# Two-layer graph neural network with typed edges and gated node update

A Trainium2 kernel in raw Bass, and a series of changes to it. Each change is traced through the code, then its result is given.

Each engine runs its own instruction stream, and the streams are ordered only by named semaphores such as `c_nrm`, `exp1` and `st_q`. A prologue normalizes `x`, builds `h0_tab`, and has `dve_scan` test, among other bounds, whether the destinations of each block of edges fit a window of `WIN` nodes from that block's base. An input that meets them all runs the `f0` and `f1` functions, which visit each edge group once; any other input runs `l0` and `l1`, which sweep every window of nodes. Layer 0 gathers rows of `h0_tab`, sums them by destination and stores the tables `p_tab`, `q_tab`, `h_tab` and `c_tab`. Layer 1 gathers rows of `p_tab`, loads windows of `q_tab` into `qwin`, expands them with one-hot matrices, sums the messages into `accs` and ends with a gated update stored to `out`.

## The inputs

The reference program's inputs, by name, type and shape:

~~~text
x: float32 [6250, 128]
src: int32 [106250]
dst: int32 [106250]
edge_type_4: int32 [106250]
edge_weight: float32 [106250]
L0_gnn_W: float32 [128, 128]
L0_gnn_b: float32 [128]
L1_gnn_W1: float32 [4, 256, 128]
L1_gnn_b1: float32 [4, 128]
L1_gnn_W2: float32 [4, 128, 128]
L1_gnn_b2: float32 [4, 128]
L1_gnn_W_ih: float32 [384, 128]
L1_gnn_W_hh: float32 [384, 128]
L1_gnn_b_ih: float32 [384]
L1_gnn_b_hh: float32 [384]
~~~

## The kernel

This version passes the check below. Parts that the changes do not touch are left out, as marked.

~~~python
from contextlib import ExitStack
import numpy as np
import concourse.bass as bass
from concourse import mybir
from concourse.alu_op_type import AluOpType as ALU
F32 = mybir.dt.float32
BF16 = mybir.dt.bfloat16
I32 = mybir.dt.int32
ACT = mybir.ActivationFunctionType
AX = mybir.AxisListType.X
P = 128
WIN = 32
GT = 4
PR = 2
GP = GT // PR
NG = 4
UT = GT * NG
CW = 125
LAG = 3
FAR = 1.0e6
EPS = 1e-5
MAGIC = 12582912.0
def gnn_program(nc, x, src, dst, etype, eweight, W0, b0, W1, b1, W2, b2, Wih, Whh, bih, bhh, out):
    N, D = x.shape
    E = src.shape[0]
    T = W1.shape[0]
    KEYS = WIN * T
    NCH = N // CW
    NTILE = -(-E // P)
    NB = -(-NTILE // UT)
    NT = NB * UT
    NBLK = 4
    PB = NT // PR // NBLK
    NCOL = NT + UT
    NW = -(-N // WIN)
    NPAD = NW * WIN
    LASTB = NPAD - WIN
    PIECES = ((0, 16), (16, 32), (32, NCH))
    NPC = len(PIECES)
    assert NBLK * PB * PR == NT and PB <= P
    assert D == P and KEYS == P and NCH * CW == N and CW <= P
    h0_tab = nc.dram_tensor("h0_tab", [N, D], F32).ap()
    p_tab = nc.dram_tensor("p_tab", [N, T * D], F32).ap()
    q_tab = nc.dram_tensor("q_tab", [NPAD, T * D], F32).ap()
    h_tab = nc.dram_tensor("h_tab", [NCH * P, CW], F32).ap()
    c_tab = nc.dram_tensor("c_tab", [NCH * T, CW], F32).ap()
    base_tab = nc.dram_tensor("base_tab", [PB * (NBLK + 1)], I32).ap()
    p_rows = p_tab.rearrange("n (t d) -> (n t) d", t=T)
    q_rows = q_tab.rearrange("n (t d) -> (n t) d", t=T)
    with ExitStack() as ctx:
        def sb(name, shape, dt=F32):
            return ctx.enter_context(nc.sbuf_tensor(name, shape, dt))
        def sem(name):
            return ctx.enter_context(nc.semaphore(name))
# ... lines 55 to 59 left out
        def tmp(n, dt=F32):
            t = accs[0:PB, A0 + n * ECOL:A0 + (n + 1) * ECOL]
            return (t if dt == F32 else t.bitcast(dt)).rearrange("p (g e) -> p g e", g=NBLK)
        ECOL = NBLK * PR * P
# ... lines 64 to 99 left out
        G = sb("G", [P, NG, GT, D])
# ... lines 101 to 126 left out
        LIN = NCH * D
        x_rows = accs[0:CW, 0:LIN].rearrange("p (c d) -> p c d", d=D)
        TG = [(c, min(4, NCH - c)) for c in range(0, NCH, 4)]
        hot_rows = hot[:, :, :, :].rearrange("p a b k -> p a (b k)")
        def table_rows(k):
            m = accs[0:CW, LIN + k * 4 * D:LIN + (k + 1) * 4 * D] if k < len(TG) - 1 else G[0:CW, 0, :, :].rearrange("p t d -> p (t d)")
            return m[:, 0:TG[k][1] * D].rearrange("p (c d) -> p c d", d=D)
# ... lines 134 to 136 left out
        HALVES = (slice(0, 112), slice(112, CW))
        cntb = sb("cntb", [T + 1, 2, CW])
        g_cnt = cntb[:, 0, :]
        NGRP = NT // GT
        R0, R1 = 11, 12
        FW = D + T
        HR = 8
        NOCT = NT // (NBLK * PR)
        GO = NGRP // NOCT
# ... lines 146 to 149 left out
        def slot0(k):
            return accs[:, F0 + k * GT * FW:F0 + (k + 1) * GT * FW].rearrange("p (t f) -> p t f", f=FW)
        def ones_of(k):
            return accs[:, k * GT * CW:(k + 1) * GT * CW].rearrange("p (t n) -> p t n", n=CW)
        def slot1(k):
            if k < NG:
                return G[:, k]
            if k < 2 * NG:
                return edge0[:, (k - NG) * GT * D:(k - NG + 1) * GT * D].rearrange("p (t d) -> p t d", d=D)
            if k < 2 * NG + 2:
                return g_more[:, k - 2 * NG]
            whole = (nodehot, nodew)[k - 2 * NG - 2][:, :, :, :].rearrange("p a b n -> p (a b n)")
            return whole.rearrange("p (t d) -> p t d", d=D)
        stf = st[:, :, :].rearrange("p a b -> p (a b)")
        gru = stf[:, 0:5 * CW].rearrange("p (a b) -> p a b", a=5)
        o_st = stf[:, 2 * T * D:2 * T * D + D]
        pb = [ctx.enter_context(nc.psum_tensor(f"bank{i}", [P, 512], F32)) for i in range(8)]
        s = {n: sem("s_" + n) for n in (
            "dst_in src_in typ_in w_in w0_in w0_set bias_in wload w12_in pads const qpad zero wT sets "
            "step scan flagsum oct rows_out masks prep baseout basein "
            "rel_go pstep floats rel_in keys_in preT preC wrap x_again "
            "stats0 sqrt0 norm0_a norm0_d norm0_p zeroed xs_pad tab tab_t tab_c tab_m tab_e "
            "idx0 dv0 hot0 out0 acc0 "
            "idx1 hot1 tr1 tc1 exp1 sum1 relu1 out1 acc1 "
            "swept0 swept1 shift "
            "mid_d mid_a mid_p st_c st_h st_p st_q upd_d upd_a upd_p upd_ld upd_st "
            "iota_set c_var c_sqrt c_nrm c_hT c_h1 c_p c_pe c_q c_qe c_zero "
            "u_agg u_aggc u_gate u_rz u_pre u_tanh u_new u_out u_add").split()}
        s_x = [sem(f"s_x{i}") for i in range(NPC)]
        s_g0 = [sem(f"s_gather0_{q}") for q in range(R0)]
        s_g1 = [sem(f"s_gather1_{q}") for q in range(R1)]
        s_ld = [sem(f"s_ld{q}") for q in range(2)]
        s_q = [sem(f"s_qwin{q}") for q in range(NG)]
        class Steps:
            def __init__(self, key, names, ahead=1):
                self.sem, self.names, self.m, self.ahead = s[key], names.split(), len(names.split()), ahead
            def start(self, eng):
                eng.sem_inc(self.sem, self.ahead * self.m)
            def at(self, name, c, back=0):
                return c * self.m + ((self.ahead - back) * self.m + self.names.index(name) + 1)
            def wait(self, eng, name, c, back=0):
                eng.wait_ge(self.sem, self.at(name, c, back))
            def done(self, ins):
                ins.then_inc(self.sem, 1)
        MD = Steps("mid_d", "x1 stats mean eps inv twice half rstd h q")
        MA = Steps("mid_a", "sums cnt x1 sqrt hT p zero")
        MP = Steps("mid_p", "agg hT p q")
        UD = Steps("upd_d", "rh pre diff zdiff new out")
        UA = Steps("upd_a", "agg r z n")
        UP = Steps("upd_p", "agg gates outT")
        RING = NG
        def apart(eng):
            eng.nop(nofuse=True)
        OCT = NBLK * PR * P
        n_full = E // OCT
        n_tail = E % OCT
        LR = 96
        assert 0 < n_tail and n_full == PB - 1 and LR < n_full
        def bcast(ap, n):
            return ap.unsqueeze(2).to_broadcast([ap.shape[0], ap.shape[1], n])
        def mid(ap, n):
            return ap.unsqueeze(1).to_broadcast([ap.shape[0], n, ap.shape[1]])
        def load_edges(eng, ap, to, pads, ev):
            flat = to.rearrange("p g e -> p (g e)")
            eng.dma_start(flat[0:LR, :], ap[0:LR * OCT].rearrange("(p e) -> p e", e=OCT)).then_inc(s[ev], 16)
            eng.wait_ge(s["pads"], pads)
            eng.dma_start(flat[LR:n_full, :], ap[LR * OCT:n_full * OCT].rearrange("(p e) -> p e", e=OCT)).then_inc(s[ev], 16)
            eng.dma_start(flat[n_full:PB, 0:n_tail], ap[E - n_tail:E].rearrange("(a e) -> a e", a=1)).then_inc(s[ev], 16)
        EDGES_IN = 3 * 16
        EDGE_BANK = (4, 6, 4, 6, 4, 6)
        iota_p = pb[1][:, 0:P]
        SUM_BANK = (0, 2, 3, 6)
        WLOADS = 4 * 16
# ... lines 223 to 249 left out
        def act_prologue(eng):
            eng.dma_start(w_raw[:, 0, :], W0).then_inc(s["w0_in"], 16)
            eng.dma_start(b0bc[:, :], b0.rearrange("(a d) -> a d", a=1).to_broadcast([P, D])).then_inc(s["bias_in"], 16)
            eng.dma_start(b1r[:, :], b1.rearrange("(a t) d -> a (t d)", a=1).to_broadcast([P, T * D])).then_inc(s["bias_in"], 16)
            eng.wait_ge(s["const"], 5)
            def ld(to, ap):
                eng.dma_start(to, ap).then_inc(s["wload"], 16)
# ... lines 257 to 261 left out
        def act_w0(eng):
            eng.wait_ge(s["w0_in"], 17)
            eng.activation(w0t[:, :], pb[2][:, 0:D], ACT.Copy).then_inc(s["w0_set"], 1)
        def act_weights(eng):
            eng.wait_ge(s["wT"], 1)
            eng.activation(wih[:, :, :].rearrange("p k d -> p (k d)"), pb[0][:, 0:3 * D], ACT.Copy)
            eng.activation(whh[:, :, :].rearrange("p k d -> p (k d)"), pb[3][:, 0:3 * D], ACT.Copy)
            eng.activation(bg[:, :], pb[3][:, 384:390], ACT.Copy).then_inc(s["sets"], 1)
        def act_turned(eng, ks):
            for k in ks:
# ... lines 272 to 276 left out
        def act_float(eng, k, a, a_i):
            eng.wait_ge(s[k], EDGES_IN)
            eng.activation(a, a_i, ACT.Copy).then_inc(s["floats"], 1)
        def act_root(eng, b):
            cols = slice(*PIECES[b])
            eng.wait_ge(s["stats0"], 3 * b + 1)
            eng.activation(sd0[:, cols], var0[:, cols], ACT.Sqrt).then_inc(s["sqrt0"], 1)
        def act_edges(eng, arrays):
            for n in arrays:
# ... lines 286 to 289 left out
                HK = NBLK * PR // 2
# ... lines 291 to 295 left out
        def act_wrap(eng, to, copied):
            eng.wait_ge(s["preC"], copied)
            eng.activation(to[:, NT:], to[:, 0:UT], ACT.Copy).then_inc(s["wrap"], 1)
        def pe_prologue(eng):
            eng.wait_ge(s["const"], 3)
# ... lines 301 to 355 left out
        def pool_prologue(eng):
            eng.memset(ones[:, :], 1.0).then_inc(s["const"], 1)
            eng.wait_ge(s["const"], 1)
            eng.affine_select(out=ident[:, :], in_=ones[:, :], compare_op=ALU.is_equal, fill=0.0, base=0,
                              pattern=[[-1, P]], channel_multiplier=1).then_inc(s["const"], 1)
            eng.iota(iota[:, :], [[1, KEYS]], base=0, channel_multiplier=0,
                     allow_small_or_imprecise_dtypes=True).then_inc(s["const"], 1)
            eng.iota(part[:, :], [[0, 1]], base=0, channel_multiplier=1, allow_small_or_imprecise_dtypes=True)
            eng.iota(tile_no[:, :], [[PR, NBLK]], base=0, channel_multiplier=PR * NBLK,
                     allow_small_or_imprecise_dtypes=True).then_inc(s["const"], 1)
            eng.memset(nought[:, :], 0.0)
            eng.memset(tiny[:, 0:1], 1.0).then_inc(s["const"], 1)
            eng.memset(zrows, 0.0).then_inc(s["qpad"], 1)
        def pool_edges(eng):
            eng.memset(xs[:, :, D:D + T], 0.0)
            eng.memset(xs[:, NCH, 0:D], 0.0).then_inc(s["xs_pad"], 1)
        in_order = [0]
        def seq(eng, ins):
            in_order[0] += 1
            ins.then_inc(s["step"], 1)
            eng.wait_ge(s["step"], in_order[0])
        def dve_pads(eng):
            eng.memset(dst_i[LR:PB, :, :], int(FAR)).then_inc(s["pads"], 1)
            eng.memset(src_i[LR:PB, :, :], 0).then_inc(s["pads"], 1)
            eng.memset(typ_i[LR:PB, :, :], 0).then_inc(s["pads"], 1)
            eng.memset(w_a[LR:PB, :, :], 0.0).then_inc(s["pads"], 1)
        def dve_scan(eng):
            eng.wait_ge(s["const"], 4)
            eng.wait_ge(s["dst_in"], EDGES_IN)
            eng.tensor_scalar(cap_a, dst_i, float(N - 1), None, ALU.min)
            eng.tensor_reduce(low[:, :], dst_i, AX, ALU.min)
            eng.tensor_copy(oct_f[:, 0:1], dst_i[:, 0, 0:1])
            eng.tensor_scalar(late[:, :], tile_no[:, :], CW / UT, -float(CW * (LAG - 1)) + 0.25, ALU.mult, ALU.add)
            seq(eng, eng.tensor_scalar(base_f[:, :], dst_i[:, :, 0], float(LASTB), None, ALU.min))
            eng.tensor_reduce(top[:, :], cap_a, AX, ALU.max)
            eng.tensor_scalar(oct_f[:, 1:2], oct_f[:, 0:1], 1.0 / CW, 0.5 / CW - 0.5, ALU.mult, ALU.add)
            seq(eng, eng.tensor_scalar(late[:, :], late[:, :], float(LASTB), None, ALU.min))
            eng.tensor_tensor(bad[:, 0, :], base_f[:, :], late[:, :], ALU.is_lt)
            eng.tensor_tensor(bad[:, 1, :], low[:, :], base_f[:, :], ALU.is_lt)
            eng.tensor_scalar(bad[:, 3, :], top[:, :], oct_f[:, 0:1], float(CW) - 0.5, ALU.subtract, ALU.is_gt)
            eng.tensor_scalar(bad[:, 4, :], low[:, :], oct_f[:, 0:1], None, ALU.is_lt)
            eng.tensor_scalar(oct_f[:, 1:2], oct_f[:, 1:2], MAGIC, None, ALU.add)
            seq(eng, eng.tensor_tensor(top[:, :], top[:, :], base_f[:, :], ALU.subtract))
            eng.tensor_scalar(oct_f[:, 1:2], oct_f[:, 1:2], -MAGIC, None, ALU.add)
            seq(eng, eng.tensor_scalar(bad[:, 2, :], top[:, :], float(WIN) - 0.5, None, ALU.is_gt))
            eng.tensor_reduce(badp[0:PB, 0:1], bad[:, :, :], mybir.AxisListType.XY, ALU.max).then_inc(s["scan"], 1)
        def dve_octets(eng):
            seq(eng, eng.tensor_scalar(oct_f[:, 2:3], oct_f[:, 1:2], float(CW), None, ALU.mult))
            seq(eng, eng.tensor_tensor(oct_f[:, 3:4], oct_f[:, 0:1], oct_f[:, 2:3], ALU.subtract))
            eng.tensor_scalar(oct_d[:, :], ident[0:PB, 0:PB], oct_f[:, 3:4], None, ALU.mult).then_inc(s["oct"], 1)
        def dve_flag(eng):
            eng.wait_ge(s["flagsum"], 1)
            seq(eng, eng.tensor_scalar(badp[:, 0:1], pb[4][:, 0:1], 0.5, None, ALU.is_gt))
            eng.tensor_copy(flag_i[:, :], badp[0:1, 0:1]).then_inc(s["prep"], 1)
            eng.tensor_scalar(badp[:, 1:2], badp[:, 0:1], -1.0, 1.0, ALU.mult, ALU.add).then_inc(s["prep"], 1)
            eng.wait_ge(s["prep"], 2)
            eng.tensor_scalar(base_f[:, :], base_f[:, :], badp[0:PB, 1:2], None, ALU.mult).then_inc(s["prep"], 1)
            seq(eng, eng.tensor_scalar(oct_f[:, 1:3], oct_f[:, 1:3], badp[0:PB, 1:2], None, ALU.mult))
            eng.tensor_copy(base_i[:, NBLK:NBLK + 1], oct_f[:, 1:2]).then_inc(s["prep"], 1)
            eng.wait_ge(s["prep"], 3)
            eng.tensor_copy(base_i[:, 0:NBLK], base_f[:, :]).then_inc(s["prep"], 1)
            eng.tensor_scalar(oct_f[:, 3:4], badp[0:PB, 1:2], float(CW), None, ALU.mult).then_inc(s["rel_go"], 1)
        def dve_masks(eng):
            eng.wait_ge(s["rows_out"], 1)
            eng.tensor_scalar(from_t, pb[5][0:CW, 0:PB], part[0:CW, :], None, ALU.is_le)
            eng.tensor_scalar(next_t, pb[5][0:CW, 0:PB], part[0:CW, :], None, ALU.is_gt).then_inc(s["masks"], 1)
        pool_order = [0]
        def pool_seq(eng, ins):
            pool_order[0] += 1
            ins.then_inc(s["pstep"], 1)
            eng.wait_ge(s["pstep"], pool_order[0])
        def pool_rel(eng):
            eng.wait_ge(s["rel_go"], 1)
            dst_o, rel_o, key_o = (a.rearrange("p g e -> p (g e)") for a in (dst_i, rel_a, key_a))
            pool_seq(eng, eng.tensor_scalar(rel_o, dst_o, oct_f[:, 2:3], None, ALU.subtract))
            pool_seq(eng, eng.tensor_scalar(key_o, rel_o, float(CW) - 0.5, oct_f[:, 3:4], ALU.is_gt, ALU.mult))
            eng.tensor_tensor(rel_o, rel_o, key_o, ALU.subtract).then_inc(s["rel_in"], 1)
        def dve_keys(eng):
            eng.wait_ge(s["rel_in"], 1)
            eng.wait_ge(s["floats"], 2)
            eng.scalar_tensor_tensor(src4_a, src_a, float(T), typ_a, ALU.mult, ALU.add).then_inc(s["keys_in"], 1)
            seq(eng, eng.tensor_tensor(cap_a, dst_i, bcast(base_f[:, :], PR * P), ALU.subtract))
            eng.scalar_tensor_tensor(key_a, cap_a, float(T), typ_a, ALU.mult, ALU.add).then_inc(s["keys_in"], 1)
        def dve_gate_bias(eng):
            eng.wait_ge(s["sets"], 1)
            eng.tensor_tensor(brz[:, :], bg[:, 0:2], bg[:, 3:5], ALU.add)
# ... lines 442 to 460 left out
        def ln_act(eng, S, D_, c):
            D_.wait(eng, "eps", c)
            S.done(eng.activation(sd[0:CW, :], mv[0:CW, 1:2], ACT.Sqrt))
        def shares(b):
            c0, c1 = PIECES[b]
            n = c1 - c0
            return range(c0, c0 + n * 7 // 16), range(c0 + n * 7 // 16, c0 + n * 11 // 16), range(c0 + n * 11 // 16, c1)
        def dve_stats(eng, b):
            eng.wait_ge(s_x[b], 32)
            for c in range(*PIECES[b]):
                ins = eng.bn_stats(xstats[:, c, :], x_rows[:, c, :])
            seq(eng, ins)
# ... lines 473 to 492 left out
        def act_normalize(eng, b):
            eng.wait_ge(s["stats0"], 3 * b + 3)
            for c in shares(b)[0]:
                ins = eng.activation(x_rows[:, c, :], x_rows[:, c, :], ACT.Relu, bias=shift0[:, c:c + 1], scale=sd0[:, c:c + 1])
            ins.then_inc(s["norm0_a"], 1)
        def scaled(eng, b, share):
            eng.wait_ge(s["stats0"], 3 * b + 3)
            for c in share:
                ins = eng.tensor_scalar(x_rows[:, c, :], x_rows[:, c, :], sd0[:, c:c + 1], shift0[:, c:c + 1],
                                        ALU.mult, ALU.add)
            return ins
        def dve_normalize(eng, b):
            scaled(eng, b, shares(b)[1]).then_inc(s["norm0_d"], 1)
        def pool_normalize(eng, b):
            scaled(eng, b, shares(b)[2]).then_inc(s["norm0_p"], 1)
# ... lines 508 to 514 left out
        def h0_stored(eng):
            eng.wait_ge(s["tab"], 32 * len(TG))
        def sp_store_h0(eng):
            for k, (c, n) in enumerate(TG):
                eng.wait_ge(s["tab_e"], k + 1)
                for h in HALVES:
                    eng.dma_start(h0_lin[h, c:c + n, :], table_rows(k)[h]).then_inc(s["tab"], 16)
        X_AGAIN = 2 * NPC * 16
        def layer(eng, step, chunk, sweep_start=None, sweep_end=None):
            def body(j, n, w, last=False):
                for q in range(NG):
                    step(j, n, q, w, NG - q if last else NG)
# ... lines 527 to 547 left out
        def grp(name, g, back=0):
            return s[name], g.gi + (RING + 1 - back)
        def pairs_in(eng, key, g, back=0, p=0):
            eng.wait_ge(s[key], g.pair + (RING * GP - back * GP + p))
        def bases(eng, pair, many, top=LASTB):
            _, v = nc.values_load_multi_w_load_instructions(
                base_row[0:1, pair:pair + many], engines=[eng.engine], min_val=0, max_val=top,
                skip_runtime_bounds_check_because="they were clamped to this range")
            return v
        def first_rownos(eng, layer_no, table, ev):
            eng.tensor_copy(rowno[:, layer_no, :], table[:, 0:UT]).then_inc(s[ev], NG)
        def next_rownos(eng, layer_no, table, ev, g):
            eng.tensor_copy(rowno[:, layer_no, g.slot * GT:(g.slot + 1) * GT],
                            table[:, bass.ds(g.col + UT, GT)]).then_inc(s[ev], 1)
        def sums_in(eng, key, pairs):
            eng.wait_ge(s[key], pairs + RING * GP)
        def l0_pool(eng):
# ... lines 565 to 573 left out
            def step(j, n, q, w, left):
# ... lines 575 to 577 left out
                for t in range(GT):
                    k = g.slot * GT + t
                    eng.indirect_dma_start(G[:, g.slot, t, :], None, h0_tab,
                                           bass.IndirectOffsetOnAxis(rowno[:, 0, k:k + 1], 0)).then_inc(s_g0[g.slot], 16)
            layer(eng, step, lambda c, pairs, k: None, sweep_end=sweep_end)
        def l0_dve(eng):
# ... lines 584 to 600 left out
            AHEAD = 2
            def step(j, n, q, w, left):
# ... lines 603 to 608 left out
                for p in range(GP):
# ... lines 610 to 613 left out
                    a = cnt[:, bass.ds(b, WIN)]
                    eng.tensor_tensor(a, o[0:T + 1, 256 + p * WIN:256 + (p + 1) * WIN], a, ALU.add).then_inc(s["acc0"], 1)
            def sweep_start(n, w):
                for a in range(AHEAD):
                    hots(Group(0, n, 0, a))
            def sweep_end(w):
                eng.wait_ge(s["hot0"], (w + 1) * (NB * NG) + RING)
                eng.tensor_scalar(rel_t[:, :], rel_t[:, :], float(-WIN), None, ALU.add).then_inc(s["shift"], 1)
                eng.wait_ge(s["shift"], w + 1)
            def chunk(c, pairs, k):
# ... lines 624 to 637 left out
        def l0_act(eng):
            h0_stored(eng)
            eng.wait_ge(s["preT"], 6)
            eng.activation(accs[:, A0:], nought[:, :].to_broadcast([P, NPAD * T - A0]), ACT.Copy).then_inc(s["zeroed"], 1)
            MA.start(eng)
            def chunk(c, pairs, k):
# ... lines 644 to 687 left out
            def sweep_end(w):
                eng.wait_ge(s["swept0"], w + 1)
# ... lines 690 to 708 left out
            def store(kind, to, ap):
                eng.dma_start(to, ap).then_inc(s["st_" + kind], 16)
# ... lines 711 to 724 left out
        ALL_STORED = 16 + 16 * NCH
        def l1_pool(eng):
# ... lines 727 to 734 left out
            R = NW * NB * NG
            eng.wait_ge(s["out0"], R + RING)
            def step(j, n, q, w, left):
# ... lines 738 to 741 left out
                for t in range(GT):
                    k = g.slot * GT + t
                    eng.indirect_dma_start(G[:, g.slot, t, :], None, p_rows,
                                           bass.IndirectOffsetOnAxis(rowno[:, 1, k:k + 1], 0)).then_inc(s_g1[g.slot], 16)
            layer(eng, step, lambda c, pairs, k: None, sweep_end=sweep_end)
        def l1_sp(eng):
            for k in ("st_p", "st_q", "st_h", "st_c"):
                eng.wait_ge(s[k], ALL_STORED)
            def chunk(c, pairs, k):
                if k == 0:
                    UD.wait(eng, "diff", c, 1)
                    eng.dma_start(h1s[:, :], h_tab[bass.ds(c * P, P), :]).then_inc(s["upd_ld"], 16)
                    eng.dma_start(g_cnt[0:T, :], c_tab[bass.ds(c * T, T), :]).then_inc(s["upd_ld"], 16)
                if k == NG - 1:
                    UD.wait(eng, "out", c)
                    eng.dma_start(out[bass.ds(c * CW, CW), :], o_st[0:CW, :]).then_inc(s["upd_st"], 16)
            AHEAD = NG // 2
            def windows(g, w):
                eng.wait_ge(*grp("exp1", g, NG))
                for p in range(GP):
                    b = w * WIN
                    eng.dma_start(qwin[:, g.slot, p, :], q_rows[bass.ds(b * T, KEYS), :]).then_inc(s_q[g.slot], 16)
            def step(j, n, q, w, left):
                if AHEAD < left:
                    windows(Group(j, n, q, AHEAD), w)
            def sweep_start(n, w):
                for a in range(AHEAD):
                    windows(Group(0, n, 0, a), w)
            layer(eng, step, chunk, sweep_start)
            eng.wait_ge(s["upd_st"], 16 * NCH + 16)
        def l1_dve(eng):
# ... lines 773 to 781 left out
            def hots(g):
                eng.wait_ge(*grp("out1", g, NG))
                eng.tensor_tensor(hot[:, g.slot], mid(iota[:, :], GT), bcast(key_t[:, bass.ds(g.col, GT)], KEYS),
                                  ALU.is_equal).then_inc(s["hot1"], 1)
# ... lines 786 to 792 left out
            def step(j, n, q, w, left):
# ... lines 794 to 799 left out
                for p in range(GP):
                    pairs_in(eng, "acc1", g, p=p)
                    a = accs[:, bass.ds(w * WIN * T, KEYS)]
                    eng.tensor_tensor(a, pb[4 + g.two][:, p * KEYS:(p + 1) * KEYS], a, ALU.add).then_inc(s["acc1"], 1)
            def sweep_start(n, w):
                for a in range(3):
                    hots(Group(0, n, 0, a))
                total(Group(0, n, 0))
            def sweep_end(w):
                eng.wait_ge(s["hot1"], (w + 1) * (NB * NG) + RING)
                eng.tensor_scalar(key_t[:, :], key_t[:, :], float(-KEYS), None, ALU.add).then_inc(s["shift"], 1)
                eng.wait_ge(s["shift"], w + (1 + NW))
                eng.wait_ge(s["swept1"], w + 1)
# ... lines 813 to 831 left out
        def l1_act(eng):
# ... lines 833 to 836 left out
            def hot_copy(g):
                eng.wait_ge(*grp("tr1", g))
                eng.wait_ge(*grp("exp1", g, 2))
                eng.activation(hotT[:, g.two, :], pb[g.two][:, :], ACT.Copy).then_inc(s["tc1"], 1)
            def relu(g):
                eng.wait_ge(*grp("sum1", g))
                eng.activation(rows[:, g.two], rows[:, g.two], ACT.Relu).then_inc(s["relu1"], 1)
            def step(j, n, q, w, left):
                if 1 < left:
                    relu(Group(j, n, q, 1))
                if 3 < left:
                    hot_copy(Group(j, n, q, 3))
            def sweep_start(n, w):
                hot_copy(Group(0, n, 0))
                hot_copy(Group(0, n, 0, 1))
                relu(Group(0, n, 0))
                hot_copy(Group(0, n, 0, 2))
# ... lines 854 to 868 left out
        def l1_pe(eng):
# ... lines 870 to 872 left out
            R = NW * NT // PR
# ... lines 874 to 876 left out
            def turn(g):
                eng.wait_ge(*grp("hot1", g))
                eng.wait_ge(*grp("tc1", g, 2))
                for t in range(GT):
                    ins = eng.transpose(pb[g.two][:, t * P:(t + 1) * P], hot[:, g.slot, t, :], ident[:, :])
                ins.then_inc(s["tr1"], 1)
            def expand(g):
                eng.wait_ge(*grp("tc1", g))
                eng.wait_ge(s_q[g.slot], g.loaded)
                eng.wait_ge(*grp("sum1", g, 2))
                for t in range(GT):
# ... lines 888 to 898 left out
            def step(j, n, q, w, left):
                if 1 < left:
                    expand(Group(j, n, q, 1))
                sums(Group(j, n, q))
                if 3 < left:
                    turn(Group(j, n, q, 3))
            def sweep_start(n, w):
                turn(Group(0, n, 0))
                turn(Group(0, n, 0, 1))
                expand(Group(0, n, 0))
                turn(Group(0, n, 0, 2))
# ... lines 910 to 934 left out
        def ready(c):
            return NG * (c + LAG)
        def chunk_at(g, after):
            c, r = divmod(g - after, NG)
            c -= LAG
            return c if r == 0 and 0 <= c < NCH else None
        STEPS0 = NGRP + 17
        STEPS1 = NGRP + 6
        def f0_pool(eng):
# ... lines 944 to 946 left out
            for g in range(NGRP):
                if g >= R0:
                    eng.wait_ge(s["out0"], g - R0 + 1)
                for t in range(GT):
                    k = g * GT + t
                    eng.indirect_dma_start(slot0(g % R0)[:, t, 0:D], None, h0_tab,
                                           bass.IndirectOffsetOnAxis(src_t[:, k:k + 1], 0)).then_inc(s_g0[g % R0], 16)
        D_STATS, A_ROOT, D_NRM, P_TURN, A_HID, P_P, P_Q, A_P, D_Q = 1, 1, 6, 7, 7, 12, 13, 12, 15
        SEEN0, WEIGHED0 = 6, 4
        def f0_dve(eng):
            eng.wait_ge(s["preC"], 4)
            eng.wait_ge(s["tab_c"], len(TG))
            eng.wait_ge(s["xs_pad"], 1)
            eng.tensor_copy(iota_p, iota[:, :]).then_inc(s["iota_set"], 1)
            eng.wait_ge(s["iota_set"], 1)
            h0_stored(eng)
            def hots(g):
                cols, G0 = slice(g * GT, (g + 1) * GT), slot0(g % R0)
                if g >= HR:
                    eng.wait_ge(s["out0"], g - HR + 1)
                eng.tensor_tensor(G0[:, :, D:FW], mid(iota_p[:, 0:T], GT), bcast(typ_t[:, cols], T), ALU.is_equal)
                eng.tensor_tensor(ones_of(g % HR), mid(iota_p[:, 0:CW], GT), bcast(rel_t[:, cols], CW),
                                  ALU.is_equal).then_inc(s["hot0"], 1)
            def variance(c):
                xc, mean_var, var = xs[0:CW, c, 0:D], mv2[0:CW, c % 2, :], mv2[0:CW, c % 2, 1:2]
                eng.wait_ge(s["acc0"], ready(c) // GO)
                if c >= 2:
                    eng.wait_ge(s["c_nrm"], c - 1)
                seq(eng, eng.bn_stats(stats[0:CW, 0, :], xc))
                seq(eng, eng.bn_aggr(mean_var, stats[0:CW, 0, :]))
                eng.tensor_scalar(var, var, EPS, None, ALU.add).then_inc(s["c_var"], 1)
            def normalize(c):
                xc, sq, r = xs[0:CW, c, 0:D], sd2[0:CW, c % 2, :], rs[0:CW, :]
                mean, var = mv2[0:CW, c % 2, 0:1], mv2[0:CW, c % 2, 1:2]
                eng.wait_ge(s["c_var"], c + 1)
                eng.wait_ge(s["c_sqrt"], c + 1)
                if c:
                    eng.wait_ge(s["c_nrm"], c)
                seq(eng, eng.reciprocal(r, sq))
                seq(eng, eng.scalar_tensor_tensor(sq, r, var, sq, ALU.mult, ALU.add))
                seq(eng, eng.reciprocal(r, sq))
                if c:
                    eng.wait_ge(s["c_hT"], c)
                eng.tensor_scalar(st[0:CW, 0, P:2 * P], xc, mean, r, ALU.subtract, ALU.mult).then_inc(s["c_nrm"], 1)
            def q_out(c):
                eng.wait_ge(s["c_q"], c + 1)
                eng.wait_ge(s["st_q"], c * 16 + 16)
                eng.tensor_tensor(st[0:CW, 2, :], pb[5][0:CW, :], b1r[0:CW, :], ALU.add).then_inc(s["c_qe"], 1)
            def gather_sums(o, b):
                eng.wait_ge(s["out0"], (o + 1) * GO)
                if o:
                    eng.wait_ge(s["acc0"], o)
                else:
                    eng.wait_ge(s["x_again"], X_AGAIN)
                got = pb[SUM_BANK[o % 4]][0:CW, 0:FW]
                for n, m in ((0, from_t), (1, next_t)):
                    a = xs[0:CW, bass.ds(b + n, 1), :].rearrange("p a f -> p (a f)")
                    ins = eng.scalar_tensor_tensor(a, got, m[:, o:o + 1], a, ALU.mult, ALU.add)
                ins.then_inc(s["acc0"], 1)
# ... lines 1006 to 1019 left out
        def f0_act(eng):
            h0_stored(eng)
            eng.wait_ge(s["preT"], 6)
            ZW = -(-(NPAD * T - A0) // NCH)
            def zero(ap):
                eng.activation(ap, nought[0:ap.shape[0], :].to_broadcast([ap.shape[0], ap.shape[1]]), ACT.Copy).then_inc(s["zeroed"], 1)
            def weigh(g):
                G0 = slot0(g % R0)
                eng.wait_ge(s_g0[g % R0], 16 * GT * (g // R0 + 1))
                for t in range(GT):
                    ins = eng.activation(G0[:, t, 0:D], G0[:, t, 0:D], ACT.Copy, scale=w_t[:, g * GT + t:g * GT + t + 1])
                ins.then_inc(s["dv0"], 1)
            def root(c):
                eng.wait_ge(s["c_var"], c + 1)
                if c >= 2:
                    eng.wait_ge(s["c_nrm"], c - 1)
                eng.activation(sd2[0:CW, c % 2, :], mv2[0:CW, c % 2, 1:2], ACT.Sqrt).then_inc(s["c_sqrt"], 1)
            def hidden(c):
                eng.wait_ge(s["c_hT"], c + 1)
                if c >= 2:
                    eng.wait_ge(s["c_q"], c - 1)
                eng.wait_ge(s["st_h"], max(c, 1) * 16)
                eng.wait_ge(s["st_c"], max(c, 1) * 16)
                eng.activation(h1b[:, c % 2, :], pb[4][:, 0:CW], ACT.Relu, scale=2.0)
                eng.activation(cntb[0:T, c % 2, :], pb[4][0:T, 128:128 + CW], ACT.Copy).then_inc(s["c_h1"], 1)
            def p_out(c):
                eng.wait_ge(s["c_p"], c + 1)
                eng.wait_ge(s["st_p"], c * 16 + 16)
                eng.activation(st[0:CW, 1, :], pb[7][0:CW, :], ACT.Copy).then_inc(s["c_pe"], 1)
            def clear(c):
                part_c = accs[:, A0 + c * ZW:min(A0 + (c + 1) * ZW, NPAD * T)]
                eng.activation(part_c, nought[:, :].to_broadcast([P, part_c.shape[1]]), ACT.Copy).then_inc(s["c_zero"], 1)
            for g in range(-WEIGHED0, STEPS0):
                if g + WEIGHED0 < NGRP:
                    weigh(g + WEIGHED0)
                if (c := chunk_at(g, A_HID)) is not None:
                    hidden(c)
                if (c := chunk_at(g, A_ROOT)) is not None:
                    root(c)
                if (c := chunk_at(g, A_P)) is not None:
                    p_out(c)
                    clear(c)
                if g == 0:
                    zero(accs[:, HR * GT * CW:LIN])
                    zero(accs[:, F0 + R0 * GT * FW:A0])
            eng.wait_ge(s["out0"], NGRP)
            zero(accs[:, 0:HR * GT * CW])
            for k in range(R0):
                zero(accs[:, F0 + k * GT * FW:F0 + (k + 1) * GT * FW])
        def f0_pe(eng):
            eng.wait_ge(s["preC"], 6)
# ... lines 1071 to 1083 left out
            def turned(c):
                eng.wait_ge(s["c_nrm"], c + 1)
                if c:
                    eng.wait_ge(s["c_h1"], c)
                eng.transpose(pb[4][:, 0:CW], st[0:CW, 0, P:2 * P], ident[0:CW, 0:CW])
                eng.transpose(pb[4][0:T, 128:128 + CW], xs[0:CW, c, D:FW], ident[0:CW, 0:CW]).then_inc(s["c_hT"], 1)
            def p_rows_of(c):
                eng.wait_ge(s["c_h1"], c + 1)
                if c:
                    eng.wait_ge(s["c_pe"], c)
                eng.matmul(pb[7][0:CW, :], h1b[:, c % 2, :], w1a[:, :, :].rearrange("f t g -> f (t g)"),
                           start=True, stop=True).then_inc(s["c_p"], 1)
            def q_rows_of(c):
                eng.wait_ge(s["c_h1"], c + 1)
                if c:
                    eng.wait_ge(s["c_qe"], c)
                eng.matmul(pb[5][0:CW, :], h1b[:, c % 2, :], w1b[:, :, :].rearrange("f t g -> f (t g)"),
                           start=True, stop=True).then_inc(s["c_q"], 1)
            for g in range(STEPS0):
                if g < NGRP:
# ... lines 1104 to 1110 left out
        def f0_sp(eng):
            for c in range(NCH):
                eng.wait_ge(s["c_h1"], c + 1)
                eng.wait_ge(s["st_c"], c * 16 + 16)
                eng.wait_ge(s["st_h"], c * 16 + 16)
                eng.dma_start(c_tab[c * T:(c + 1) * T, :], cntb[0:T, c % 2, :]).then_inc(s["st_c"], 16)
                eng.dma_start(h_tab[c * P:(c + 1) * P, :], h1b[:, c % 2, :]).then_inc(s["st_h"], 16)
                eng.wait_ge(s["c_pe"], c + 1)
                for h in (HALVES if c == NCH - 1 else (slice(0, CW),)):
                    eng.dma_start(p_tab[c * CW + h.start:c * CW + h.stop, :], st[h, 1, :]).then_inc(s["st_p"], 16)
                eng.wait_ge(s["c_qe"], c + 1)
                eng.dma_start(q_tab[c * CW:(c + 1) * CW, :], st[0:CW, 2, :]).then_inc(s["st_q"], 16)
        def f1_pool(eng):
            eng.wait_ge(s["out0"], NGRP)
            eng.wait_ge(s["preC"], 5)
            eng.wait_ge(s["st_p"], ALL_STORED + 16)
            for g in range(NGRP):
                if g >= R1:
                    eng.wait_ge(s["sum1"], g - R1 + 1)
                for t in range(GT):
                    k = g * GT + t
                    eng.indirect_dma_start(slot1(g % R1)[:, t, :], None, p_rows,
                                           bass.IndirectOffsetOnAxis(src4_t[:, k:k + 1], 0)).then_inc(s_g1[g % R1], 16)
        def f1_sp(eng):
            for k in ("st_p", "st_q", "st_h", "st_c"):
                eng.wait_ge(s[k], ALL_STORED + (16 if k == "st_p" else 0))
            def windows(g, base):
                if g >= NG:
                    eng.wait_ge(s["exp1"], g - NG + 1)
                for p in range(GP):
                    b = base[g % 2 * GP + p]
                    eng.dma_start(qwin[:, g % NG, p, :], q_rows[bass.ds(b * T, KEYS), :]).then_inc(s_q[g % NG], 16)
            def node_rows(c):
                if c >= 2:
                    eng.wait_ge(s["u_new"], c - 1)
                eng.dma_start(h1b[:, c % 2, :], h_tab[c * P:(c + 1) * P, :]).then_inc(s_ld[c % 2], 16)
                eng.dma_start(cntb[0:T, c % 2, :], c_tab[c * T:(c + 1) * T, :]).then_inc(s_ld[c % 2], 16)
            def finished(c):
                eng.wait_ge(s["u_add"], c + 1)
                eng.dma_start(out[c * CW:(c + 1) * CW, :], o_st[0:CW, :]).then_inc(s["upd_st"], 16)
            for g in range(-2, STEPS1):
                if g + 2 < NGRP:
                    if g % 2 == 0:
                        base = bases(eng, (g + 2) * GP, 2 * GP)
                    windows(g + 2, base)
                if (c := chunk_at(g, -2)) is not None:
                    node_rows(c)
                if (c := chunk_at(g, 5)) is not None:
                    finished(c)
            eng.wait_ge(s["upd_st"], 16 * NCH + 16)
        def f1_dve(eng):
            h0_stored(eng)
            dve_gate_bias(eng)
            def hots(g):
                if g >= NG:
                    eng.wait_ge(s["out1"], g - NG + 1)
                eng.tensor_tensor(hot[:, g % NG], mid(iota_p, GT), bcast(key_t[:, g * GT:(g + 1) * GT], KEYS),
                                  ALU.is_equal).then_inc(s["hot1"], 1)
            def total(g):
# ... lines 1170 to 1176 left out
            def candidate(c):
                eng.wait_ge(s["u_rz"], c + 1)
                if c:
                    eng.wait_ge(s["u_out"], c)
                seq(eng, eng.scalar_tensor_tensor(d, pb[7][:, 128:128 + CW], bg[:, 5:6], r, ALU.add, ALU.mult))
                eng.tensor_tensor(d, pb[7][:, 0:CW], d, ALU.add).then_inc(s["u_pre"], 1)
            def blend(c):
                eng.wait_ge(s["u_tanh"], c + 1)
                seq(eng, eng.tensor_tensor(d, h1b[:, c % 2, :], n_, ALU.subtract))
                seq(eng, eng.tensor_tensor(d, d, z, ALU.mult))
                eng.tensor_tensor(d, d, n_, ALU.add).then_inc(s["u_new"], 1)
            def add_x(c):
                eng.wait_ge(s["u_out"], c + 1)
                eng.wait_ge(s["upd_st"], c * 16 + 16)
                eng.tensor_tensor(o_st[0:CW, :], pb[7][0:CW, 256:256 + D], xs[0:CW, c, 0:D], ALU.add).then_inc(s["u_add"], 1)
            for g in range(-3, STEPS1):
# ... lines 1193 to 1202 left out
                if 0 <= g < NGRP:
                    if g == 0:
                        eng.wait_ge(s["zeroed"], R0 + 3)
                        eng.wait_ge(s["c_zero"], NCH)
                    if g % NG == 0:
                        base = bases(eng, g * GP, NG * GP)
                    eng.wait_ge(s["out1"], g + 1)
                    for p in range(GP):
                        if g or p:
                            eng.wait_ge(s["acc1"], g * GP + p)
                        a = accs[:, bass.ds(base[g % NG * GP + p] * T, KEYS)]
                        eng.tensor_tensor(a, pb[4 + g % 2][:, p * KEYS:(p + 1) * KEYS], a, ALU.add).then_inc(s["acc1"], 1)
        def f1_act(eng):
            eng.activation(tiny[:, 1:2], tiny[:, 0:1], ACT.Sigmoid)
            def hot_copy(g):
                eng.wait_ge(s["tr1"], g + 1)
                if g >= 2:
                    eng.wait_ge(s["exp1"], g - 1)
                eng.activation(hotT[:, g % 2, :], pb[0][:, :], ACT.Copy).then_inc(s["tc1"], 1)
            def relu(g):
                eng.wait_ge(s["sum1"], g + 1)
                eng.activation(rows[:, g % 2], rows[:, g % 2], ACT.Relu).then_inc(s["relu1"], 1)
            def agg_copy(c):
                eng.wait_ge(s["u_agg"], c + 1)
                if c:
                    eng.wait_ge(s["u_gate"], c)
                eng.activation(gru[:, 0, :], pb[6][:, 0:CW], ACT.Copy).then_inc(s["u_aggc"], 1)
            def gates(c):
                eng.wait_ge(s["u_gate"], c + 1)
# ... lines 1232 to 1235 left out
            def tanh(c):
                eng.wait_ge(s["u_pre"], c + 1)
                if c:
                    eng.wait_ge(s["u_new"], c)
                eng.activation(gru[:, 3, :], gru[:, 4, :], ACT.Tanh, bias=bg[:, 2:3]).then_inc(s["u_tanh"], 1)
# ... lines 1241 to 1251 left out
        def f1_pe(eng):
# ... lines 1253 to 1262 left out
            def expand(g):
                eng.wait_ge(s["tc1"], g + 1)
                eng.wait_ge(s_q[g % NG], 16 * GP * (g // NG + 1))
                if g >= 2:
                    eng.wait_ge(s["sum1"], g - 1)
# ... lines 1268 to 1301 left out
            def turned(c):
                eng.wait_ge(s["u_new"], c + 1)
                eng.transpose(pb[7][0:CW, 256:256 + D], d, ident[:, :]).then_inc(s["u_out"], 1)
# ... lines 1305 to 1328 left out
        def _(eng):
            sp_prologue(eng)
            sp_store_h0(eng)
            choose(eng, [l0_sp, l1_sp], [f0_sp, f1_sp])
# ... lines 1333 to 1397 left out
_INS = ["x", "src", "dst", "edge_type_4", "edge_weight", "L0_gnn_W", "L0_gnn_b", "L1_gnn_W1", "L1_gnn_b1", "L1_gnn_W2",
        "L1_gnn_b2", "L1_gnn_W_ih", "L1_gnn_W_hh", "L1_gnn_b_ih", "L1_gnn_b_hh"]
def kernel(**inputs):
# ... lines 1401 to 1404 left out
    for name in _INS:
        a = np.ascontiguousarray(inputs[name])
        arrays[f"in_{name}_dram"] = a
        args.append(nc.dram_tensor(f"in_{name}_dram", a.shape, mybir.dt.from_np(a.dtype), kind="ExternalInput").ap())
    out = nc.dram_tensor("out_0_dram", inputs["x"].shape, F32, kind="ExternalOutput").ap()
# ... lines 1410 to 1413 left out
~~~

## The check

Each version is built for the chip and then run in the instruction-level simulator with its race detector on. The run must end, and the outputs must be finite and agree with the reference within bounds. A version can fail by a data race (a PSUM bank conflict among them), a semaphore race, a deadlock, NaN or inf, wrong values, a read of memory that it has not written, or a refusal by the build. The simulator fills memory that was never written with NaN and refuses most reads of bytes that still belong to an earlier tile.

## Change 1, to the kernel above

~~~diff
--- before.py
+++ after.py
@@ -173,7 +173,7 @@
             "idx1 hot1 tr1 tc1 exp1 sum1 relu1 out1 acc1 "
             "swept0 swept1 shift "
             "mid_d mid_a mid_p st_c st_h st_p st_q upd_d upd_a upd_p upd_ld upd_st "
-            "iota_set c_var c_sqrt c_nrm c_hT c_h1 c_p c_pe c_q c_qe c_zero "
+            "qwin_pad iota_set c_var c_sqrt c_nrm c_hT c_h1 c_p c_pe c_q c_qe c_zero "
             "u_agg u_aggc u_gate u_rz u_pre u_tanh u_new u_out u_add").split()}
         s_x = [sem(f"s_x{i}") for i in range(NPC)]
         s_g0 = [sem(f"s_gather0_{q}") for q in range(R0)]
@@ -397,7 +397,7 @@
             eng.tensor_scalar(oct_f[:, 1:2], oct_f[:, 1:2], MAGIC, None, ALU.add)
             seq(eng, eng.tensor_tensor(top[:, :], top[:, :], base_f[:, :], ALU.subtract))
             eng.tensor_scalar(oct_f[:, 1:2], oct_f[:, 1:2], -MAGIC, None, ALU.add)
-            seq(eng, eng.tensor_scalar(bad[:, 2, :], top[:, :], float(WIN) - 0.5, None, ALU.is_gt))
+            seq(eng, eng.tensor_scalar(bad[:, 2, :], top[:, :], float(WIN - 1) - 0.5, None, ALU.is_gt))
             eng.tensor_reduce(badp[0:PB, 0:1], bad[:, :, :], mybir.AxisListType.XY, ALU.max).then_inc(s["scan"], 1)
         def dve_octets(eng):
             seq(eng, eng.tensor_scalar(oct_f[:, 2:3], oct_f[:, 1:2], float(CW), None, ALU.mult))
@@ -1049,6 +1049,8 @@
             def clear(c):
                 part_c = accs[:, A0 + c * ZW:min(A0 + (c + 1) * ZW, NPAD * T)]
                 eng.activation(part_c, nought[:, :].to_broadcast([P, part_c.shape[1]]), ACT.Copy).then_inc(s["c_zero"], 1)
+            pad = qwin[3 * WIN:P, :, :, :].rearrange("p a b d -> p (a b d)")
+            eng.activation(pad, nought[3 * WIN:P, :].to_broadcast([P - 3 * WIN, pad.shape[1]]), ACT.Copy).then_inc(s["qwin_pad"], 1)
             for g in range(-WEIGHED0, STEPS0):
                 if g + WEIGHED0 < NGRP:
                     weigh(g + WEIGHED0)
@@ -1134,12 +1136,13 @@
         def f1_sp(eng):
             for k in ("st_p", "st_q", "st_h", "st_c"):
                 eng.wait_ge(s[k], ALL_STORED + (16 if k == "st_p" else 0))
+            eng.wait_ge(s["qwin_pad"], 1)
             def windows(g, base):
                 if g >= NG:
                     eng.wait_ge(s["exp1"], g - NG + 1)
                 for p in range(GP):
                     b = base[g % 2 * GP + p]
-                    eng.dma_start(qwin[:, g % NG, p, :], q_rows[bass.ds(b * T, KEYS), :]).then_inc(s_q[g % NG], 16)
+                    eng.dma_start(qwin[0:KEYS - T, g % NG, p, :], q_rows[bass.ds(b * T, KEYS - T), :]).then_inc(s_q[g % NG], 16)
             def node_rows(c):
                 if c >= 2:
                     eng.wait_ge(s["u_new"], c - 1)
~~~

The change lowers the `bad[:, 2, :]` bound by one node, has `f1_sp` load only the first `KEYS - T` partitions of each `qwin` window, and has `f0_act` zero `qwin` from partition 96 up, signalled by `qwin_pad`. Two things are to be checked: whether every key the fast path matches lies below `KEYS - T`, and whether `qwin` is free when `f0_act` writes it and zeroed before the loads.

`dve_scan` takes `top` and `low` over each block of `PR * P` = 256 edges, subtracts the base from `top`, and now sets `bad[:, 2, :]` above 30.5; `bad[:, 1, :]` catches any destination below the base. `KEYS == P` with `WIN = 32` makes `T` 4, and `key_a` is the offset times `T` plus the type. An unflagged edge has an offset of 0 to 30, so its key is at most 30 · 4 + 3 = 123, and 124 rows are loaded. A flagged input uses `l1_sp`, whose loads keep all `KEYS` rows.

Besides the window loads, the printed lines write `qwin` only through `w_raw`, its view for the raw weights, and `act_weights` waits for `wT`, which comes behind PE's reads of that view, before `f0_act` runs. The ACT copy zeroes partitions 96 to 127 of every window and adds 1 to `qwin_pad`. `f1_sp` waits for 1 before it calls `windows`, so the loads onto partitions 96 to 123 follow the zeroing. `expand` waits on `s_q` for `16 * GP` = 32 per use of a slot, so it reads behind both. Partitions 124 to 127 hold zeros there, against one-hot rows that no key sets.

Verdict: it passes the check.

Result: the version passed the check.

## Change 2, on top of change 1

~~~diff
--- before.py
+++ after.py
@@ -1136,7 +1136,6 @@
         def f1_sp(eng):
             for k in ("st_p", "st_q", "st_h", "st_c"):
                 eng.wait_ge(s[k], ALL_STORED + (16 if k == "st_p" else 0))
-            eng.wait_ge(s["qwin_pad"], 1)
             def windows(g, base):
                 if g >= NG:
                     eng.wait_ge(s["exp1"], g - NG + 1)
~~~

The change removes `f1_sp`'s wait on `qwin_pad`, leaving the zeroing of `qwin` in `f0_act` and the loads of `KEYS - T` rows as they are. Two things are to be checked: whether the remaining waits of `f1_sp` order the zeroing before the loads that write partitions 96 to 123, and whether `expand` reads partitions 124 to 127 only after the zeroing has completed.

The zeroing stands in `f0_act` ahead of its loop, so on the ACT queue every `hidden(c)` and `p_out(c)` comes behind it. `f0_sp` waits for `c_h1` at `c + 1` before it stores chunk `c` to `c_tab` and `h_tab`, and `f1_sp` still waits for `st_c` and `st_h` at `ALL_STORED`, `16 + 16 * NCH`, which needs those stores. The Trainium skill's PSUM page makes the ScalarE queue strict FIFO. `hidden` already rests on in-order completion there: its copy into `h1b` carries no increment, and the store of `h1b` goes by the `c_h1` of the next activation. So the first `c_h1` covers the zeroing, and the loads onto partitions 96 to 123 follow it.

`expand` waits for `s_q` at 32 per use of a slot, and those loads are issued behind the waits just named. It also waits for `tc1`, which `hot_copy` in `f1_act` raises on ACT. The loads write only `qwin[0:KEYS - T, ...]`, partitions 0 to 123, so 124 to 127 keep their zeros, and the bound of 30.5 keeps every key at 123 or below.

Verdict: it passes the check.

Result: the version passed the check.

## Change 3, to the kernel above

~~~diff
--- before.py
+++ after.py
@@ -980,8 +980,6 @@
                 mean, var = mv2[0:CW, c % 2, 0:1], mv2[0:CW, c % 2, 1:2]
                 eng.wait_ge(s["c_var"], c + 1)
                 eng.wait_ge(s["c_sqrt"], c + 1)
-                if c:
-                    eng.wait_ge(s["c_nrm"], c)
                 seq(eng, eng.reciprocal(r, sq))
                 seq(eng, eng.scalar_tensor_tensor(sq, r, var, sq, ALU.mult, ALU.add))
                 seq(eng, eng.reciprocal(r, sq))
~~~

The change removes from `normalize` in `f0_dve` the wait on `c_nrm` for the preceding chunk, which stood before the first `reciprocal` into `rs`. Two things are to be checked: whether the preceding chunk's last `tensor_scalar` is known to have finished reading `rs` before that `reciprocal` writes it, and whether the write to `st[0:CW, 0, P:2 * P]` stays ordered after the earlier write and the transpose's read.

The last `tensor_scalar` of `normalize` reads `r`, which is `rs[0:CW, :]`, and reports only on `c_nrm`; `rs` has one copy for all chunks. With `D_STATS` = 1, `D_NRM` = 6 and `NG` = 4, `variance(c + 1)` falls one step before `normalize(c)`, and its wait for `c_nrm` at `c` covers the preceding read. The final chunk, `NCH - 1`, has no such `variance` before it. Its remaining waits are `c_var` at `NCH`, raised one step before `normalize(NCH - 2)` was issued, and `c_sqrt`, whose `root` waits only for that same `c_var` and for `c_nrm` at `NCH - 2`, which covers the chunk before that. Neither covers the `tensor_scalar` of `normalize(NCH - 2)`. FIFO order on DVE gives no completion, so the first `reciprocal` writes `rs` unordered against that read: a data race.

The write to `st[0:CW, 0, P:2 * P]` still follows `eng.wait_ge(s["c_hT"], c)`. `turned(c - 1)` raises it after waiting for `c_nrm` at `c` and transposing that region, so this place is ordered. That wait stands behind both reciprocals, too late to protect `rs`.

Verdict: it fails with a data race.

Result: the version failed with a data race.

~~~text
RaceCondition: Single-core race (core 0)
WRITE(rs) without proper synchronization with prior op READ(rs) which is DVE instruction #1166, but this WRITE is only synchronized with DVE instructions through #1165.
Prior Instruction I-20804 : DVE TensorScalarPtr wait:S[s_c_hT]>=48 out=[dt.float32@st_set+128:[[1536, 125], [1, 128]]] in=[dt.float32@xs_set+6336:[[6732, 125], [1, 128]], dt.float32@mv2_set:[[4, 125], [1, 1]], dt.float32@rs_set:[[1, 125], [1, 1]]] op0=AluOpType.subtract reverse0=False op1=AluOpType.mult reverse1=False apply_transpose=False is_tensor_scalar_addr=False is_scalar_tensor_tensor=False is_tensor_tensor_scan=False negate_second_output=False  update:S[s_c_nrm]++1
[cut]
~~~

## Change 4, to the kernel above

~~~diff
--- before.py
+++ after.py
@@ -397,7 +397,7 @@
             eng.tensor_scalar(oct_f[:, 1:2], oct_f[:, 1:2], MAGIC, None, ALU.add)
             seq(eng, eng.tensor_tensor(top[:, :], top[:, :], base_f[:, :], ALU.subtract))
             eng.tensor_scalar(oct_f[:, 1:2], oct_f[:, 1:2], -MAGIC, None, ALU.add)
-            seq(eng, eng.tensor_scalar(bad[:, 2, :], top[:, :], float(WIN) - 0.5, None, ALU.is_gt))
+            seq(eng, eng.tensor_scalar(bad[:, 2, :], top[:, :], float(WIN - 1) - 0.5, None, ALU.is_gt))
             eng.tensor_reduce(badp[0:PB, 0:1], bad[:, :, :], mybir.AxisListType.XY, ALU.max).then_inc(s["scan"], 1)
         def dve_octets(eng):
             seq(eng, eng.tensor_scalar(oct_f[:, 2:3], oct_f[:, 1:2], float(CW), None, ALU.mult))
~~~

The change lowers by one node the bound in `dve_scan` above which `bad[:, 2, :]` is set, and leaves the loads of `qwin` at `KEYS` rows. Two things are to be checked: whether an input flagged only under the new bound gets right results from the `l0` and `l1` functions, and whether an input still unflagged has all its keys inside the windows that the `f1` functions use.

`dve_flag` turns any set entry of `bad` into the flag and forms `badp[:, 1:2]` as one minus it. For a flagged input that factor is 0, so `base_f`, `oct_f[:, 1:3]` and the `CW` correction in `oct_f[:, 3:4]` all become 0. `key_a` is then `dst` times `T` plus the type, and `rel_a` is `dst` itself. The `sweep_end` functions subtract `WIN` from `rel_t` and `KEYS` from `key_t` after each window, and `NW * WIN` = `NPAD` covers all `N` nodes. Each edge therefore matches in exactly one sweep, however wide its block was; `l1_sp` loads `KEYS` rows from `w * WIN`.

An input that stays unflagged has `top` minus base at most 30, and `bad[:, 1, :]` keeps `low` at or above the base. With `T` = 4 its keys run from 0 to 30 · 4 + 3 = 123. `f1_sp` loads 128 rows from the same base, and `hots` compares against 128 values of `iota_p`, so every key has its row and its column of `accs`. The new bound only moves inputs to the sweeping functions.

Verdict: it passes the check.

Result: the version passed the check.
